# A change to a kernel

A Trainium2 kernel in Tile for eight cores. Each change is traced through the code before it is run; then its result is given, and at the end why.

## The inputs

From the reference program:

~~~python
kernel_name = 'mk_decoder_preln_d1_seqx_r4_e6a87b'
~~~

The reference program's inputs, by name, type and shape, before any split over the cores:

~~~text
x: bfloat16 [4, 512, 512]
ctx_2048: bfloat16 [4, 512, 512]
L0_attn_Wk: bfloat16 [512, 512]
L0_attn_Wv: bfloat16 [512, 512]
L0_attn_Wr: bfloat16 [512, 512]
L0_attn_Wo: bfloat16 [512, 512]
L0_attn_tm_k: bfloat16 [1, 1, 512]
L0_attn_tm_v: bfloat16 [1, 1, 512]
L0_attn_tm_r: bfloat16 [1, 1, 512]
L0_attn_time_decay: bfloat16 [512]
L0_attn_time_first: bfloat16 [512]
L0_attn_ln_g: bfloat16 [512]
L0_attn_ln_b: bfloat16 [512]
L0_xattn_w: bfloat16 [512]
L0_xattn_u: bfloat16 [512]
L0_ffn_gate_w: bfloat16 [1408, 512]
L0_ffn_up_w: bfloat16 [1408, 512]
L0_ffn_down_w: bfloat16 [512, 1408]
L0_ffn_gate_s: bfloat16 [1408]
L0_ffn_up_s: bfloat16 [1408]
L0_ffn_down_s: bfloat16 [512]
~~~

## The kernel

This version passes the check below.

~~~python
import numpy as np
from concourse import mybir
import concourse.bass as bass
from concourse import masks
A = mybir.AluOpType
F = mybir.ActivationFunctionType
F32 = mybir.dt.float32
BF = mybir.dt.bfloat16
GROUPS = [list(range(8))]
P, C, T, NJ, H = 128, 4, 256, 11, 128
IS, IH, HS = 176, 88, 64
EPS = 1e-5
BIG = 1.0e38
SHIFT = 20.0
def input_shard_spec():
    tok = (("core_a", "core_b"), "hbm", None)
    every = ("core_a", "core_b", "hbm")
    return {"x": tok, "ctx_2048": tok, "L0_ffn_gate_w": (every, None), "L0_ffn_up_w": (every, None),
            "L0_ffn_down_w": (every, None), "L0_ffn_gate_s": (every,), "L0_ffn_up_s": (every,),
            "L0_ffn_down_s": (every,)}
def kernel(tc, ins, outs):
    nc = tc.nc
    ve, sc, gp, pe, sp = nc.vector, nc.scalar, nc.gpsimd, nc.tensor, nc.sync
    table = np.zeros((8, P, 4), np.float32)
    for r in range(8):
        odd = float(r % 2)
        table[r, :, 0] = odd
        table[r, :, 1] = 1.0 - odd
        table[r, :, 2] = (odd - 1.0) * BIG
    table = nc.inline_tensor(table, name="parity_table")
    iota = nc.inline_tensor(np.tile(np.concatenate([np.arange(T), np.arange(H - 1, -1, -1)]).astype(np.float32), (P, 1)), name="step_table")
    with tc.sbuf_pool(name="sb", bufs=1) as sb, \
            tc.psum_pool(name="bk", bufs=5) as bkp, tc.psum_pool(name="tp", bufs=2) as tpp, tc.psum_pool(name="jk", bufs=1) as jkp, \
            tc.manual_schedule():
        shared = {"y2": "kb", "rd2": "rd", "e1": "d1", "e1v": "d2", "x2": "s1", "z3": "kbu",
                  "k2": "PL", "xc3": "xc1", "sq3": "sq1", "hdn": "nWk", "sg": "nWv", "ev": "xx", "dgc": "nWr", "rowmax": "mn", "junk2": "rl", "G": "xmWr", "lnd": "nWv2",
                  "or10": "tWk", "or11": "tWv"}
        def bank(shape=(P, C, H), dt=F32):
            return bkp.tile(list(shape), dt, name="bk", tag="bk")
        def tp(shape, dt):
            return tpp.tile(list(shape), dt, name="tp", tag="tp")
        def st(shape, dt, name, tag=None):
            return sb.tile(list(shape), dt, name=name, tag=tag or shared.get(name, name))
        hsl = [slice(0, H), slice(H, T)]
        jkw = st([P, 512], BF, "jkw")
        jk = jkp.tile([P, 512], F32, name="jk")
        gp.memset(jkw[:], 0.0)
        def keep_warm(n):
            for _ in range(n):
                pe.matmul(jk[:], jkw[:, 0:P], jkw[:], start=True, stop=True)
        def exchange(dst, src):
            with tc.collective(replica_groups=GROUPS, shared_outs=[dst[:]], sems=1) as cc:
                n = cc.remote_dma_broadcast_einops(dst[:], src, remote_sem=cc.sems[0], repeat="R p f -> S p R f")
                cc.wait_inc(cc.sems[0], n, acquire=[dst[:]])
        xt = st([P, 2, 512], BF, "xt")
        xv = ins["x"][0].rearrange("(a p) d -> a p d", p=P)
        wn = {n: st([P, C, 512], BF, "n" + n) for n in ("Wk", "Wv", "Wr", "Wo")}
        def wload(n):
            sp.dma_start(out=wn[n][:], in_=ins["L0_attn_" + n].rearrange("(m p) d -> p m d", p=P))
        pr1 = st([12, P], BF, "pr1")
        names = ("L0_attn_time_first", "L0_attn_ln_g", "L0_attn_ln_b", "L0_xattn_w", "L0_xattn_u")
        pr2 = st([4 * len(names), P], BF, "pr2")
        pr3 = st([4, IH], BF, "pr3")
        pr4 = st([1, HS], BF, "pr4")
        col = {n.split("_", 1)[1]: 4 * i for i, n in enumerate(names)}
        def pload(eng, i):
            eng.dma_start(out=pr2[4 * i:4 * i + 4, :], in_=ins[names[i]].rearrange("(c p) -> c p", p=P))
        par = st([P, 4], F32, "par")
        steps = st([P, T + H], F32, "steps")
        rsteps = steps[:, T:T + H]
        ct = st([P, 2, 512], BF, "ct")
        gsn = st([IH, 2, 512], BF, "gsn")
        usn = st([IH, 2, 512], BF, "usn")
        dsn = st([HS, NJ * P], BF, "dsn")
        sp.dma_start(out=xt[:, 0, :], in_=xv[0])
        sc.dma_start(out=xt[:, 1, :], in_=xv[1])
        for i, n in enumerate(("L0_attn_tm_k", "L0_attn_tm_v", "L0_attn_tm_r")):
            sp.dma_start(out=pr1[4 * i:4 * i + 4, :], in_=ins[n][0].rearrange("a (c p) -> (a c) p", p=P))
        wload("Wk")
        sp.dma_start(out=pr3[0:2, :], in_=ins["L0_ffn_gate_s"].rearrange("(a p) -> a p", p=IH))
        sp.dma_start(out=pr3[2:4, :], in_=ins["L0_ffn_up_s"].rearrange("(a p) -> a p", p=IH))
        sp.dma_start(out=pr4[:], in_=ins["L0_ffn_down_s"].rearrange("(a p) -> a p", p=HS))
        wload("Wv")
        pid_a = sc.partition_id()
        sc.dma_start(out=par[:], in_=table[bass.ds(pid_a, 1), :, :].rearrange("a p f -> (a p) f"))
        sp.dma_start(out=steps[:], in_=iota[:, :])
        slot = (ve.partition_id() // 2) * 2
        ident = st([P, P], BF, "ident")
        ones = st([P, P], BF, "ones")
        eps = st([P, 1], F32, "eps")
        nhalf = st([P, 1], F32, "nhalf")
        zero = st([P, 1], F32, "zero")
        masks.make_identity(nc, ident[:])
        gp.memset(ones[:], 1.0 / 512.0)
        gp.memset(eps[:], EPS)
        gp.memset(nhalf[:], -0.5)
        gp.memset(zero[:], 0.0)
        for i in range(len(names)):
            pload(gp, i)
        warm = st([P, 1], F32, "warm")
        sc.activation(warm[:], zero[:], F.Exp)
        bst = st([P, 2, 6], F32, "bst")
        mv = st([P, 2, 2], F32, "mv")
        v0 = st([P, 2], F32, "v0")
        rs0 = st([P, 2], F32, "rs0")
        xn = st([P, 2, 512], BF, "xn")
        tm = st([P, 12], F32, "tm")
        tmi = st([P, 3 * C], F32, "tmi")
        keep_warm(8)
        tp1 = bank([P, 12], BF)
        pe.transpose(tp1[:], pr1[:], ident[0:12, 0:12])
        sc.copy(tm[:], tp1[:])
        for a in range(2):
            ve.bn_stats(bst[:, a, :], xt[:, a, :])
            ve.bn_aggr(mv[:, a, :], bst[:, a, :])
            ve.tensor_scalar(v0[:, a:a + 1], mv[:, a, 1:2], EPS, None, A.add)
            gp.tensor_tensor(rs0[:, a:a + 1], v0[:, a:a + 1], nhalf[:], A.pow)
        nmu = st([P, 2], F32, "nmu")
        for a in range(2):
            ve.tensor_scalar(xn[:, a, :], xt[:, a, :], mv[:, a, 0:1], rs0[:, a:a + 1], A.subtract, A.mult)
            if a == 0:
                ve.tensor_scalar(tmi[:], tm[:], -1.0, 1.0, A.mult, A.add)
                ve.tensor_scalar(nmu[:], mv[:, :, 0], -1.0, None, A.mult)
        xcen = st([P, 2, 512], BF, "xcen")
        def xcenter(a):
            gp.tensor_scalar(xcen[:, a, :], xt[:, a, :], 1.0, nmu[:, a:a + 1], A.mult, A.add)
        xcenter(0)
        ptx = [bank([P, C, H], BF), bank([P, C, H], BF)]
        def xtrans(a):
            for c in range(C):
                pe.transpose(ptx[a][:, c, :], xn[:, a, c * P:(c + 1) * P], ident[:])
        wt = {n: st([P, C, 512], BF, "t" + n) for n in ("Wk", "Wv", "Wr", "Wo")}
        def wtrans(n, h):
            pt = tp([P, 2, 512], BF)
            for q in range(2):
                c = 2 * h + q
                for m in range(C):
                    pe.transpose(pt[:, q, m * P:(m + 1) * P], wn[n][:, m, c * P:(c + 1) * P], ident[:])
            return pt
        def wevac(n, h, pt, copy):
            copy(wt[n][:, 2 * h:2 * h + 2, :], pt[:])
        xx = st([P, C, T], BF, "xx")
        xs = st([P, C, T], BF, "xs")
        hs = st([P, C], BF, "hs")
        hr = st([P, 8, C], BF, "hr")
        xm = {n: [st([P, C, T], BF, "m%d%s" % (i, n)) for i in range(2)] for n in ("Wv", "Wr")}
        def mix(n, i, o):
            src, scale = ((xx, tm), (xs, tmi))[i]
            for c in range(C):
                gp.tensor_scalar(xm[n][i][:, c, :], src[:, c, :], scale[:, o + c:o + c + 1], 0.0, A.mult, A.add)
        xtrans(0)
        ve.tensor_copy(xx[:, :, hsl[0]], ptx[0][:])
        ve.tensor_copy(xs[:, :, 1:H + 1], ptx[0][:])
        xtrans(1)
        ve.tensor_copy(hs[:], ptx[1][:, :, H - 1])
        ve.tensor_copy(xx[:, :, hsl[1]], ptx[1][:])
        ve.tensor_copy(xs[:, :, H + 1:T], ptx[1][:, :, 0:H - 1])
        exchange(hr, hs[:])
        gp.memset(wn["Wr"][0:1, 0, 0:2], 0.0)
        gp.memset(wn["Wo"][0:1, 0, 0:2], 0.0)
        gp.memset(gsn[0:1, 0, 0:2], 0.0)
        gp.memset(ct[0:1, 0, 0:2], 0.0)
        wload("Wr")
        wload("Wo")
        sp.dma_start(out=gsn[:], in_=ins["L0_ffn_gate_w"].rearrange("(a p) d -> p a d", p=IH))
        sp.dma_start(out=usn[:], in_=ins["L0_ffn_up_w"].rearrange("(a p) d -> p a d", p=IH))
        sp.dma_start(out=dsn[:], in_=ins["L0_ffn_down_w"][:, :])
        xcenter(1)
        mix("Wv", 0, 4)
        sp.dma_start(out=ct[:], in_=ins["ctx_2048"][0].rearrange("(a p) d -> p a d", p=P))
        wk2 = st([P, C, 512], BF, "wk2")
        pq = st([P, 20], F32, "pq")
        fs = st([P, 5], F32, "fs")
        tp2 = bank([P, 25], BF)
        pe.transpose(tp2[:, 0:20], pr2[:], ident[0:20, 0:20])
        pe.transpose(tp2[0:IH, 20:24], pr3[:], ident[0:4, 0:4])
        pe.transpose(tp2[0:HS, 24:25], pr4[:], ident[0:1, 0:1])
        def ctrans(n, c, new):
            pt = new([P, 512], BF)
            for m in range(C):
                pe.transpose(pt[:, m * P:(m + 1) * P], wn[n][:, m, c * P:(c + 1) * P], ident[:])
            return pt
        def ve_scale(dst, c, pt, sk, o):
            ve.tensor_scalar(dst[:, c, :], pt[:], sk[:, o + c:o + c + 1], None, A.mult)
        def sc_scale(dst, c, pt, sk, o):
            sc.mul(dst[:, c, :], pt[:], sk[:, o + c:o + c + 1])
        kps = [bank([P, 2, T]), bank([P, 2, T])]
        def kmm(ps, w, rhs, c, first, last, ms=range(C)):
            for m in ms:
                pe.matmul(ps[m // 2][:, m % 2, :], w[:, c, m * P:(m + 1) * P], rhs[:, c, :], start=first and m % 2 == 0, stop=last and m % 2 == 1)
        wk = wt["Wk"]
        order = (0, 2, 1, 3)
        pk = {}
        for c in order:
            pk[c] = ctrans("Wk", c, tp if c in (0, 2) else bank)
        ve_scale(wk, 0, pk[0], tm, 0)
        sc_scale(wk, 2, pk[2], tm, 0)
        ve_scale(wk, 1, pk[1], tm, 0)
        sc_scale(wk, 3, pk[3], tm, 0)
        ve_scale(wk2, 0, pk[0], tmi, 0)
        sc_scale(wk2, 2, pk[2], tmi, 0)
        ve_scale(wk2, 1, pk[1], tmi, 0)
        ve_scale(wk2, 3, pk[3], tmi, 0)
        ve.tensor_scalar(xs[:, :, 0], hr[:, bass.ds(slot, 1), :].rearrange("p a f -> p (a f)"), par[:, 0:1], None, A.mult)
        for c in order:
            kmm(kps, wk, xx, c, c == 0, False)
        mix("Wv", 1, 4)
        mix("Wr", 0, 8)
        sc.copy(pq[:], tp2[:, 0:20])
        sc.copy(fs[0:IH, 0:4], tp2[0:IH, 20:24])
        sc.copy(fs[0:HS, 4:5], tp2[0:HS, 24:25])
        def prms(n, k=C):
            return pq[:, col[n]:col[n] + k]
        kb = st([P, C, T], BF, "kb")
        for m2 in range(2):
            for i, c in enumerate((0, 1, 3, 2)):
                kmm(kps, wk2, xs, c, False, i == 3, (2 * m2, 2 * m2 + 1))
        hgb = st([P, 2 * C], F32, "hgb")
        uu = st([P, 2, C], F32, "uu")
        ew = st([P, C], F32, "ew")
        eu = st([P, C], F32, "eu")
        G = st([P, C, T], BF, "G")
        Gr = st([P, C, H], BF, "Gr")
        g128 = st([P, C], F32, "g128")
        def wcol(c):
            return pq[:, col["xattn_w"] + c:col["xattn_w"] + c + 1]
        sc.activation(ew[:], prms("xattn_w"), F.Exp)
        sc.copy(kb[:, 0:2, :], kps[0][:])
        sc.copy(kb[:, 2:4, :], kps[1][:])
        wv = [wtrans("Wv", 0), wtrans("Wv", 1)]
        wevac("Wv", 0, wv[0], sc.copy)
        wevac("Wv", 1, wv[1], sc.copy)
        dgf = st([IH, 4, IH], BF, "dgf")
        gp.tensor_tensor(dgf[:], ident[0:IH, 0:IH].unsqueeze(1).to_broadcast([IH, 4, IH]),
                         fs[0:IH, 0:4].unsqueeze(2).to_broadcast([IH, 4, IH]), A.mult)
        def proj(n):
            ps = [bank([P, 2, T]), bank([P, 2, T])]
            for i in range(2):
                for c in range(C):
                    kmm(ps, wt[n], xm[n][i], c, i == 0 and c == 0, i == 1 and c == C - 1)
            return ps
        vps = proj("Wv")
        PL = st([P, C, T], BF, "PL")
        for c in range(C):
            ve.tensor_tensor_scan(PL[:, c, :], zero[:, 0:1].to_broadcast([P, T]), kb[:, c, :], -BIG, A.add, A.max)
        mE = st([P, C], F32, "mE")
        mR = st([P, 8, C], F32, "mR")
        nmE = st([P, C], F32, "nmE")
        ve.tensor_copy(mE[:], PL[:, :, T - 1])
        ve.tensor_scalar(nmE[:], PL[:, :, T - 1], -1.0, None, A.mult)
        exchange(mR, mE[:])
        mix("Wr", 1, 8)
        wr = [wtrans("Wr", 0), wtrans("Wr", 1)]
        kbu = st([P, C, T], BF, "kbu")
        gp.tensor_tensor(kbu[:], kb[:], prms("attn_time_first").unsqueeze(2).to_broadcast([P, C, T]), A.add)
        vb = st([P, C, T], BF, "vb")
        ve.tensor_scalar(uu[:, 0, :], prms("xattn_u"), -60.0, 85.0, A.max, A.min)
        ve.tensor_scalar(hgb[:], pq[:, col["attn_ln_g"]:col["attn_ln_g"] + 2 * C], 0.5, None, A.mult)
        ve.tensor_scalar(uu[:, 1, :], uu[:, 0, :], 0.0, 0.5, A.max, A.mult)
        ve.tensor_scalar(uu[:, 1, :], uu[:, 1, :], -SHIFT, None, A.add)
        wmean = st([P, C], F32, "wmean")
        wmeanb = st([P, C], BF, "wmeanb")
        woc = st([P, C, 512], BF, "woc")
        def wo_mean():
            pm = bank([P, C])
            for c in range(C):
                for m in range(C):
                    pe.matmul(pm[:, c:c + 1], wn["Wo"][:, m, c * P:(c + 1) * P], ones[:, 0:1], start=c == 0 and m == 0, stop=c == C - 1 and m == C - 1)
            return pm
        def wo_unit(h):
            pt = wtrans("Wo", h)
            for q in range(2):
                c = 2 * h + q
                sc.activation(woc[:, c, :], pt[:, q, :], F.Identity, bias=wmean[:, c:c + 1])
        f2l = st([P, C, T], BF, "f2l")
        cE = st([P, 2, C], F32, "cE")
        cR = st([P, 8, 2 * C], F32, "cR")
        junk = st([P, C, T], BF, "junk", "xs")
        for c in range(C):
            sc.activation(f2l[:, c, :], kb[:, c, :], F.Exp, bias=nmE[:, c:c + 1], accum_out=cE[:, 1, c:c + 1])
        wevac("Wr", 0, wr[0], sc.copy)
        for m2 in range(2):
            sc.copy(vb[:, 2 * m2:2 * m2 + 2, :], vps[m2][:])
        dgd = st([HS, HS], BF, "dgd")
        gl, ul, dl = st([P, C, IS], BF, "gl"), st([P, C, IS], BF, "ul"), st([P, NJ, HS], BF, "dl")
        def share(src, dst, o):
            for h in range(2):
                pt = tp([P, 2, IS], F32)
                for q in range(2):
                    c = 2 * h + q
                    for a in range(2):
                        pe.matmul(pt[:, q, a * IH:(a + 1) * IH], src[:, a, c * P:(c + 1) * P], dgf[:, o + a, :], start=True, stop=True)
                sc.copy(dst[:, 2 * h:2 * h + 2, :], pt[:])
        def share_down():
            for j0, j1 in ((0, 8), (8, NJ)):
                pt = tp([P, j1 - j0, HS], F32)
                for j in range(j0, j1):
                    pe.matmul(pt[:, j - j0, :], dsn[:, j * P:(j + 1) * P], dgd[:], start=True, stop=True)
                sc.copy(dl[:, j0:j1, :], pt[:])
        def share_g():
            share(gsn, gl, 0)
            share(usn, ul, 2)
        mc = st([P, C], F32, "mc")
        ve.tensor_scalar(mc[:], mR[:, bass.ds(slot, 1), :].rearrange("p a f -> p (a f)"), par[:, 0:1], par[:, 2:3], A.mult, A.add)
        PP = st([P, C, T], BF, "PP")
        PS1 = st([P, C, T], BF, "PS1")
        for c in range(C):
            ve.tensor_scalar(PP[:, c, :], PL[:, c, :], mc[:, c:c + 1], None, A.max)
        ve.tensor_copy(PS1[:, :, 0], mc[:])
        d2 = st([P, C, T], BF, "d2")
        ve.tensor_tensor(d2[:], kb[:], PP[:], A.subtract)
        ve.tensor_copy(PS1[:, :, 1:T], PP[:, :, 0:T - 1])
        f2 = st([P, C, T], BF, "f2")
        sc.activation(f2[:], d2[:], F.Exp)
        d1 = st([P, C, T], BF, "d1")
        ve.tensor_tensor(d1[:], PS1[:], PP[:], A.subtract)
        wevac("Wr", 1, wr[1], ve.tensor_copy)
        f1 = st([P, C, T], BF, "f1")
        sc.activation(f1[:], d1[:], F.Exp)
        rps = proj("Wr")
        pm_wo = wo_mean()
        keep_warm(4)
        s1 = st([P, C, T], BF, "s1")
        for c in range(C):
            ve.tensor_tensor_reduce(out=junk[:, c, :], in0=f2l[:, c, :], in1=vb[:, c, :], scale=1.0, scalar=0.0,
                                    op0=A.mult, op1=A.add, accum_out=cE[:, 0, c:c + 1])
        exchange(cR, cE[:].rearrange("p a c -> p (a c)"))
        ve.tensor_tensor(s1[:], kbu[:], PS1[:], A.subtract)
        f2v = st([P, C, T], BF, "f2v")
        rl = st([P, C, T], BF, "rl")
        mn = st([P, C, T], BF, "mn")
        ve.tensor_scalar(mn[:], s1[:], 0.0, None, A.min)
        ve.tensor_scalar(rl[:], s1[:], 0.0, None, A.max)
        th = st([P, C, T], BF, "th")
        eb = st([P, C, T], BF, "eb")
        ea = st([P, C, T], BF, "ea")
        sc.activation(eb[:], mn[:], F.Exp)
        sc.activation(ea[:], rl[:], F.Exp, scale=-1.0)
        sc.mul(wmean[:], pm_wo[:], -1.0)
        sc.copy(wmeanb[:], pm_wo[:])
        for m2 in range(2):
            sc.activation(th[:, 2 * m2:2 * m2 + 2, :], rps[m2][:], F.Tanh, scale=0.5)
        sc.preload_act_table_set("natural_log_exp_and_others")
        ev = st([P, C, T], BF, "ev")
        gT, uT, dT = st([P, C, 8, IS], BF, "gT"), st([P, C, 8, IS], BF, "uT"), st([P, 8, NJ, HS], BF, "dT")
        def gather(dst, src):
            with tc.collective(replica_groups=GROUPS, shared_outs=[dst[:]], sems=1) as cc:
                inc = sum(cc.remote_dma_broadcast_einops(dst[:, c, :, :], src[:, c, :], remote_sem=cc.sems[0], repeat="R p i -> S p R i")
                          for c in range(C))
                cc.wait_inc(cc.sems[0], inc, acquire=[dst[:]])
        sc.activation(eu[:], uu[:, 0, :], F.Exp)
        deu = st([P, C, P], BF, "deu")
        def evh(h):
            gp.tensor_tensor(ev[:, :, hsl[h]], eb[:, :, hsl[h]], vb[:, :, hsl[h]], A.mult)
        ab0 = st([P, 2 * C], F32, "ab0")
        cs = cR[:, bass.ds(slot, 1), :].rearrange("p a f -> p (a f)")
        AA = st([P, C, T + 2], BF, "AA")
        BB = st([P, C, T + 2], BF, "BB")
        ve.tensor_scalar(ab0[:], cs, par[:, 0:1], None, A.mult)
        ve.tensor_scalar(ab0[:, C:], ab0[:, C:], par[:, 1:2], None, A.add)
        ve.tensor_copy(AA[:, :, 0], ab0[:, 0:C])
        ve.tensor_copy(BB[:, :, 0], ab0[:, C:])
        def scan1(S, val, o, h):
            for c in range(C):
                init = ab0[:, o + c:o + c + 1] if h == 0 else S[:, c, H:H + 1]
                ve.tensor_tensor_scan(S[:, c, 1 + h * H:1 + h * H + H], f1[:, c, hsl[h]], val[:, c, hsl[h]], init, A.mult, A.add)
        gr = st([P, C, T], BF, "gr")
        br = st([P, C, T], BF, "br")
        def gains():
            for c in range(C):
                gp.tensor_scalar(br[:, c, :], th[:, c, :], hgb[:, C + c:C + c + 1], hgb[:, C + c:C + c + 1], A.mult, A.add)
            for c in range(C):
                gp.tensor_scalar(gr[:, c, :], th[:, c, :], hgb[:, c:c + 1], hgb[:, c:c + 1], A.mult, A.add)
        y = st([P, C, T], BF, "y")
        den = st([P, C, T], BF, "den", "m1Wv")
        num = st([P, C, T], BF, "num", "m0Wr")
        lnd = st([P, C, T], F32, "lnd")
        rd = st([P, C, T], BF, "rd")
        pden, pnum = [None] * 2, [None] * 2
        def den1(h):
            ve.tensor_tensor(den[:, :, hsl[h]], ea[:, :, hsl[h]], BB[:, :, hsl[h]], A.mult)
            pden[h] = bank()
            for c in range(C):
                pe.matmul(pden[h][:, c, :], ident[:], eb[:, c, hsl[h]], start=True, stop=False)
                pe.matmul(pden[h][:, c, :], ident[:], den[:, c, hsl[h]], start=False, stop=True)
            sc.activation(lnd[:, :, hsl[h]], pden[h][:], F.Ln)
            sc.activation(rd[:, :, hsl[h]], lnd[:, :, hsl[h]], F.Exp, scale=-1.0)
        def num1(h):
            ve.tensor_tensor(num[:, :, hsl[h]], ea[:, :, hsl[h]], AA[:, :, hsl[h]], A.mult)
            pnum[h] = bank()
            for c in range(C):
                pe.matmul(pnum[h][:, c, :], ident[:], ev[:, c, hsl[h]], start=True, stop=False)
                pe.matmul(pnum[h][:, c, :], ident[:], num[:, c, hsl[h]], start=False, stop=True)
        def y1(h):
            ve.tensor_tensor(y[:, :, hsl[h]], pnum[h][:], rd[:, :, hsl[h]], A.mult)
        class Norm:
            def __init__(self, src, name):
                self.src = src
                self.xc = st([P, C, T], BF, "xc" + name)
                self.sq = st([P, C, T], BF, "sq" + name)
                self.lv = st([P, T], F32, "lv" + name)
                self.rs = st([P, 1, T], BF, "rs" + name)
                self.ps = [None, None]
            def mean(self, h):
                self.ps[h] = bank([P, 2, H])
                for c in range(C):
                    pe.matmul(self.ps[h][:, 0, :], ones[:], self.src[:, c, hsl[h]], start=c == 0, stop=c == C - 1)
            def center(self, h):
                s = hsl[h]
                ve.tensor_tensor(self.xc[:, :, s], self.src[:, :, s], self.ps[h][:, 0:1, :].to_broadcast([P, C, H]), A.subtract)
            def var(self, h):
                s = hsl[h]
                ve.tensor_tensor(self.sq[:, :, s], self.xc[:, :, s], self.xc[:, :, s], A.mult)
                if self.ps[h] is None:
                    self.ps[h] = bank([P, 2, H])
                for c in range(C):
                    pe.matmul(self.ps[h][:, 1, :], ones[:], self.sq[:, c, s], start=c == 0, stop=c == C - 1)
                sc.activation(self.lv[:, s], self.ps[h][:, 1, :], F.Ln, bias=eps[:])
                sc.activation(self.rs[:, 0, s], self.lv[:, s], F.Exp, scale=-0.5)
            def rsb(self, h):
                return self.rs[:, :, hsl[h]].to_broadcast([P, C, H])
        n1 = Norm(y, "1")
        n2 = Norm(None, "2")
        rw = st([P, C, T], BF, "rw")
        x1c = [None, None]
        def x1start(h, lst, w, xr, ps):
            lst[h] = ps
            for m in range(C):
                pe.matmul(lst[h][:, m, :], xr[:, h, m * P:(m + 1) * P], ident[:], start=m == 0, stop=False)
                for c in range(C):
                    pe.matmul(lst[h][:, m, :], w[:, c, m * P:(m + 1) * P], br[:, c, hsl[h]], start=False, stop=False)
        def x1end(h, lst, w):
            for m in range(C):
                for c in range(C):
                    pe.matmul(lst[h][:, m, :], w[:, c, m * P:(m + 1) * P], rw[:, c, hsl[h]], start=False, stop=m == C - 1 and c == C - 1)
        def gain(h):
            ve.tensor_tensor(rw[:, :, hsl[h]], n1.xc[:, :, hsl[h]], gr[:, :, hsl[h]], A.mult)
        def rw1(h):
            s = hsl[h]
            ve.tensor_tensor(rw[:, :, s], rw[:, :, s], n1.rsb(h), A.mult)
            x1end(h, x1c, woc)
            sc.copy(n2.xc[:, :, s], x1c[h][:])
        k2 = st([P, C, T], BF, "k2")
        def kk(h):
            ve.tensor_tensor(k2[:, :, hsl[h]], n2.xc[:, :, hsl[h]], n2.rsb(h), A.mult)
        v2 = st([P, C, T], BF, "v2")
        def exchange_dt():
            with tc.collective(replica_groups=GROUPS, shared_outs=[dT[:]], sems=1) as cc:
                n = cc.remote_dma_broadcast_einops(dT[:].rearrange("p r j i -> p r (j i)"), dl[:].rearrange("p j i -> p (j i)"),
                                                   remote_sem=cc.sems[0], repeat="R p i -> S p R i")
                cc.wait_inc(cc.sems[0], n, acquire=[dT[:]])
        mu1 = st([P, 2], F32, "mu1")
        def mu(h):
            pm = bank([P, 1])
            for i, t in enumerate((br, rw)):
                for c in range(C):
                    pe.matmul(pm[:], t[:, c, hsl[h]], wmeanb[:, c:c + 1], start=i == 0 and c == 0, stop=i == 1 and c == C - 1)
            ve.tensor_tensor(mu1[:, h:h + 1], pm[:], nmu[:, h:h + 1], A.subtract)
        evh(0)
        evh(1)
        gains()
        scan1(BB, f2, C, 0)
        den1(0)
        ve.tensor_tensor(f2v[:], f2[:], vb[:], A.mult)
        keep_warm(3)
        scan1(AA, f2v, 0, 0)
        num1(0)
        wo_unit(0)
        wo_unit(1)
        scan1(BB, f2, C, 1)
        y1(0)
        n1.mean(0)
        den1(1)
        scan1(AA, f2v, 0, 1)
        n1.center(0)
        num1(1)
        n1.var(0)
        gain(0)
        x1start(0, x1c, woc, xcen, bank())
        share(gsn, gl, 0)
        gather(gT, gl)
        y1(1)
        n1.mean(1)
        rw1(0)
        n1.center(1)
        n1.var(1)
        share(usn, ul, 2)
        gather(uT, ul)
        x1start(1, x1c, woc, xcen, bank())
        gain(1)
        n2.var(0)
        ptc = tp([P, C, T], BF)
        for a in range(2):
            for c in range(C):
                pe.transpose(ptc[:, c, a * P:(a + 1) * P], ct[:, a, c * P:(c + 1) * P], ident[:])
        sc.copy(v2[:], ptc[:])
        rw1(1)
        kk(0)
        gp.tensor_tensor(deu[:], ident[:].unsqueeze(1).to_broadcast([P, C, P]), eu[:].unsqueeze(2).to_broadcast([P, C, P]), A.mult)
        gp.tensor_tensor(dgd[:], ident[0:HS, 0:HS], fs[0:HS, 4:5].to_broadcast([HS, HS]), A.mult)
        m2E = st([P, 2, C], F32, "m2E")
        m2x = st([P, C], F32, "m2x")
        m2R = st([P, 8, C], F32, "m2R")
        b1 = st([P, 2, C], F32, "b1")
        e1 = st([P, C, T], BF, "e1")
        e1v = st([P, C, T], BF, "e1v")
        PQ = [[st([P, C, H + 2], BF, "PQ%d%d" % (i, h)) for h in range(2)] for i in range(2)]
        for i in range(2):
            gp.memset(PQ[i][0][:, :, 0:1], 0.0)
        rowmax = st([P, C, H], BF, "rowmax")
        def kmax(h, dst):
            ve.tensor_tensor(rowmax[:, :, 0:64], k2[:, :, h * H:h * H + 64], k2[:, :, h * H + 64:h * H + H], A.max)
            ve.tensor_tensor(rowmax[:, :, 64:96], rowmax[:, :, 0:32], rowmax[:, :, 32:64], A.max)
            ve.tensor_reduce(dst, rowmax[:, :, 64:96], mybir.AxisListType.X, A.max)
        def bias2(h):
            ve.scalar_tensor_tensor(b1[:, h, :], m2E[:, h, :], -1.0, uu[:, 1, :], A.mult, A.subtract)
        def e2(h):
            for c in range(C):
                sc.activation(e1[:, c, hsl[h]], k2[:, c, hsl[h]], F.Exp, bias=b1[:, h, c:c + 1])
        def ev2(h):
            ve.tensor_tensor(e1v[:, :, hsl[h]], e1[:, :, hsl[h]], v2[:, :, hsl[h]], A.mult)
        def scan2(i, h):
            E = (e1v, e1)[i]
            for c in range(C):
                init = 0.0 if h == 0 else PQi[:, i, c:c + 1]
                ve.tensor_tensor_scan(PQ[i][h][:, c, 1:H + 1], ew[:, c:c + 1].to_broadcast([P, H]), E[:, c, hsl[h]], init, A.mult, A.add)
        PQi = st([P, 2, C], F32, "PQi")
        pqs = st([P, 2, C], F32, "pqs")
        pq2E = st([P, 2, C], F32, "pq2E")
        pq2R = st([P, 8, 2 * C], F32, "pq2R")
        fab = st([P, C], F32, "fab")
        n2p = [[None, None], [None, None]]
        def pe2(i, h):
            n2p[i][h] = bank()
            for c in range(C):
                pe.matmul(n2p[i][h][:, c, :], deu[:, c, :], (e1v, e1)[i][:, c, hsl[h]], start=c == 0, stop=False)
                pe.matmul(n2p[i][h][:, c, :], ident[:], PQ[i][h][:, c, 0:H], start=False, stop=False)
        kmax(0, m2E[:, 0, :])
        bias2(0)
        e2(0)
        n2.var(1)
        sc.activation(g128[:], prms("xattn_w"), F.Exp, scale=float(H))
        for c in range(C):
            sc.activation(Gr[:, c, :], rsteps, F.Exp, scale=wcol(c))
        for c in range(C):
            sc.activation(G[:, c, :], steps[:, 0:T], F.Exp, scale=wcol(c))
        share_down()
        scan2(1, 0)
        ev2(0)
        kk(1)
        kmax(1, m2x[:])
        ve.tensor_tensor(m2E[:, 1, :], m2E[:, 0, :], m2x[:], A.max)
        bias2(1)
        exchange(m2R, m2E[:, 1, :])
        e2(1)
        dmab = st([P, C], F32, "dmab")
        ve.tensor_tensor(dmab[:], m2E[:, 0, :], m2E[:, 1, :], A.subtract)
        sc.activation(fab[:], dmab[:], F.Exp)
        scan2(0, 0)
        pe2(1, 0)
        pe2(0, 0)
        for i in range(2):
            ve.tensor_tensor(PQi[:, i, :], PQ[i][0][:, :, H], fab[:], A.mult)
        ev2(1)
        junk2 = st([P, C, H], BF, "junk2")
        for i in range(2):
            for c in range(C):
                ve.tensor_tensor_reduce(out=junk2[:, c, :], in0=(e1v, e1)[i][:, c, hsl[1]], in1=Gr[:, c, :], scale=1.0, scalar=0.0,
                                        op0=A.mult, op1=A.add, accum_out=pqs[:, i, c:c + 1])
        for i in range(2):
            ve.tensor_tensor(pq2E[:, i, :], PQi[:, i, :], g128[:], A.mult)
        ve.tensor_tensor(pq2E[:], pq2E[:], pqs[:], A.add)
        exchange(pq2R, pq2E[:].rearrange("p a c -> p (a c)"))
        dm = st([P, 2, C], F32, "dm")
        fac = st([P, 2, C], F32, "fac")
        for h in range(2):
            ve.tensor_tensor(dm[:, h, :], m2R[:, bass.ds(slot, 1), :].rearrange("p a f -> p (a f)"), m2E[:, h, :], A.subtract)
        sc.activation(fac[:], dm[:], F.Exp)
        for i in range(2):
            ve.tensor_copy(PQ[i][1][:, :, 0], PQi[:, i, :])
        for h in range(2):
            mu(h)
        pqc = st([P, 2, 2, C], F32, "pqc")
        def carry(h):
            for i in range(2):
                ve.scalar_tensor_tensor(pqc[:, h, i, :], pq2R[:, bass.ds(slot, 1), i * C:(i + 1) * C].rearrange("p a f -> p (a f)"),
                                        par[:, 0:1], fac[:, h, :], A.mult, A.mult)
        dgc = st([P, 2, 2, C, P], BF, "dgc")
        x2 = st([P, C, T], BF, "x2")
        y2 = st([P, C, T], BF, "y2")
        lnd2 = st([P, C, T], F32, "lnd2", "lnd")
        rd2 = st([P, C, T], BF, "rd2")
        def dmul(eng, h, i, c):
            if eng is sc:
                sc.mul(dgc[:, h, i, c, :], ident[:], pqc[:, h, i, c:c + 1])
            else:
                ve.tensor_scalar(dgc[:, h, i, c, :], ident[:], pqc[:, h, i, c:c + 1], None, A.mult)
        def fix_den(h):
            for c, eng in ((0, ve), (2, sc), (1, ve), (3, sc)):
                dmul(eng, h, 1, c)
            for n, c in enumerate((0, 2, 1, 3)):
                pe.matmul(n2p[1][h][:, c, :], dgc[:, h, 1, c, :], G[:, c, hsl[h]], start=False, stop=n == 3)
            sc.activation(lnd2[:, :, hsl[h]], n2p[1][h][:], F.Ln)
            sc.activation(rd2[:, :, hsl[h]], lnd2[:, :, hsl[h]], F.Exp, scale=-1.0)
        def fix_num(h):
            for c in range(C):
                dmul(ve, h, 0, c)
                pe.matmul(n2p[0][h][:, c, :], dgc[:, h, 0, c, :], G[:, c, hsl[h]], start=False, stop=c == C - 1)
        n3 = Norm(x2, "3")
        z3 = st([P, C, T], BF, "z3")
        def yy(h):
            s = hsl[h]
            ve.tensor_tensor(y2[:, :, s], n2p[0][h][:], rd2[:, :, s], A.mult)
        def xx2(h):
            s = hsl[h]
            ve.tensor_tensor(x2[:, :, s], y2[:, :, s], n2.xc[:, :, s], A.add)
            n3.mean(h)
        def zz(h):
            ve.tensor_tensor(z3[:, :, hsl[h]], n3.xc[:, :, hsl[h]], n3.rsb(h), A.mult)
        exchange_dt()
        keep_warm(10)
        carry(0)
        fix_den(0)
        fix_num(0)
        scan2(1, 1)
        keep_warm(4)
        yy(0)
        xx2(0)
        carry(1)
        keep_warm(2)
        pe2(1, 1)
        n3.center(0)
        n3.var(0)
        scan2(0, 1)
        fix_den(1)
        keep_warm(2)
        pe2(0, 1)
        zz(0)
        fix_num(1)
        hdn = st([P, NJ, T], BF, "hdn")
        sg = st([P, NJ, T], BF, "sg")
        groups = ((0, 4), (4, 8), (8, NJ))
        def gateup(a, g):
            s = hsl[a]
            j0, j1 = groups[g]
            k = j1 - j0
            bks = []
            held[a, g] = bks
            for w in (gT, uT):
                bkt = bank()
                for j in range(j0, j1):
                    for c in range(C):
                        pe.matmul(bkt[:, j - j0, :], w[:, c, :, :].rearrange("p r i -> p (r i)")[:, j * P:(j + 1) * P], z3[:, c, s], start=c == 0, stop=c == C - 1)
                bks.append(bkt)
        def act(a, g):
            s = hsl[a]
            j0, j1 = groups[g]
            k = j1 - j0
            bks = held[a, g]
            sc.activation(sg[:, j0:j1, s], bks[0][:, 0:k, :], F.Silu)
            ve.tensor_tensor(hdn[:, j0:j1, s], bks[1][:, 0:k, :], sg[:, j0:j1, s], A.mult)
        held = {}
        def down(a, cut):
            s = hsl[a]
            w = 512 // cut
            outc = [st([P, 8, w], BF, "or%d%d" % (a, b)) for b in range(cut)]
            with tc.collective(replica_groups=GROUPS, shared_outs=[o[:] for o in outc], sems=cut) as cc:
                inc = []
                op = [tp([P, w], F32) for _ in range(cut)]
                for b in range(cut):
                    for c in range(b * C // cut, (b + 1) * C // cut):
                        pe.matmul(op[b][:, c * P - b * w:(c + 1) * P - b * w], x2[:, c, s], ident[:], start=c == b * C // cut, stop=False)
                    for j in range(8):
                        pe.matmul(op[b][:], hdn[:, j, s], dT[:, b * 8 // cut:(b + 1) * 8 // cut, j, :], start=False, stop=False)
                for b in range(cut):
                    for j in range(8, NJ):
                        pe.matmul(op[b][:], hdn[:, j, s], dT[:, b * 8 // cut:(b + 1) * 8 // cut, j, :], start=False, stop=j == NJ - 1)
                    ob = st([P, w], BF, "ob%d%d" % (a, b))
                    ve.tensor_scalar(ob[:], op[b][:], mu1[:, a:a + 1], None, A.add)
                    inc.append(cc.remote_dma_broadcast_einops(outc[b][:], ob[:], remote_sem=cc.sems[b], repeat="R p f -> S p R f"))
                for b in range(cut):
                    cc.wait_inc(cc.sems[b], inc[b], acquire=[outc[b][:]])
            dst = outs[0][:, :, :].flatten().rearrange("(r a p b d) -> a b p r d", r=8, a=2, p=P, b=cut)
            for b in range(cut):
                sp.dma_start(out=dst[a, b], in_=outc[b][:])
        gateup(0, 0)
        yy(1)
        xx2(1)
        n3.center(1)
        gateup(0, 1)
        n3.var(1)
        act(0, 0)
        gateup(0, 2)
        zz(1)
        act(0, 1)
        act(0, 2)
        down(0, 1)
        for g in range(3):
            gateup(1, g)
            act(1, g)
        down(1, 2)
~~~

## The check

Each version is built for the chip and then run in the instruction-level simulator with its race detector on. The run must end, and the outputs must be finite and agree with the reference within bounds. A version can fail by a data race, a semaphore race, a deadlock, NaN or inf, wrong values, a read of memory that it has not written, or a refusal by the build. The simulator fills memory that was never written with NaN and refuses most reads of bytes that still belong to an earlier tile. Tile gives a tile its slot at its first write; tiles of one tag take their slots in the order in which the code first writes them, while other ready work may be reordered; a deadlock over slots is found when the kernel is built.

## Change 1, to the kernel above

~~~diff
--- before.py
+++ after.py
@@ -93,6 +93,8 @@
         masks.make_identity(nc, ident[:])
         gp.memset(ones[:], 1.0 / 512.0)
         gp.memset(eps[:], EPS)
+        unit = st([P, P], BF, "unit")
+        gp.memset(unit[:], 1.0)
         gp.memset(nhalf[:], -0.5)
         gp.memset(zero[:], 0.0)
         for i in range(len(names)):
@@ -130,8 +132,8 @@
             for c in range(C):
                 pe.transpose(ptx[a][:, c, :], xn[:, a, c * P:(c + 1) * P], ident[:])
         wt = {n: st([P, C, 512], BF, "t" + n) for n in ("Wk", "Wv", "Wr", "Wo")}
-        def wtrans(n, h):
-            pt = tp([P, 2, 512], BF)
+        def wtrans(n, h, new=tp):
+            pt = new([P, 2, 512], BF)
             for q in range(2):
                 c = 2 * h + q
                 for m in range(C):
@@ -143,7 +145,8 @@
         xs = st([P, C, T], BF, "xs")
         hs = st([P, C], BF, "hs")
         hr = st([P, 8, C], BF, "hr")
-        xm = {n: [st([P, C, T], BF, "m%d%s" % (i, n)) for i in range(2)] for n in ("Wv", "Wr")}
+        xm = {"Wv": [st([P, C, T], BF, "m0Wv")], "Wr": [st([P, C, T], BF, "m%dWr" % i) for i in range(2)]}
+        diff = st([P, C, T], BF, "diff")
         def mix(n, i, o):
             src, scale = ((xx, tm), (xs, tmi))[i]
             for c in range(C):
@@ -166,7 +169,6 @@
         sp.dma_start(out=usn[:], in_=ins["L0_ffn_up_w"].rearrange("(a p) d -> p a d", p=IH))
         sp.dma_start(out=dsn[:], in_=ins["L0_ffn_down_w"][:, :])
         xcenter(1)
-        mix("Wv", 0, 4)
         sp.dma_start(out=ct[:], in_=ins["ctx_2048"][0].rearrange("(a p) d -> p a d", p=P))
         wk2 = st([P, C, 512], BF, "wk2")
         pq = st([P, 20], F32, "pq")
@@ -202,10 +204,14 @@
         ve_scale(wk2, 1, pk[1], tmi, 0)
         ve_scale(wk2, 3, pk[3], tmi, 0)
         ve.tensor_scalar(xs[:, :, 0], hr[:, bass.ds(slot, 1), :].rearrange("p a f -> p (a f)"), par[:, 0:1], None, A.mult)
+        ve.tensor_tensor(diff[:], xx[:], xs[:], A.subtract)
+        for c in range(C):
+            ve.tensor_scalar(diff[:, c, :], diff[:, c, :], tm[:, 4 + c:5 + c], None, A.mult)
+        ve.tensor_tensor(xm["Wv"][0][:], diff[:], xs[:], A.add)
         for c in order:
             kmm(kps, wk, xx, c, c == 0, False)
-        mix("Wv", 1, 4)
         mix("Wr", 0, 8)
+        mix("Wr", 1, 8)
         sc.copy(pq[:], tp2[:, 0:20])
         sc.copy(fs[0:IH, 0:4], tp2[0:IH, 20:24])
         sc.copy(fs[0:HS, 4:5], tp2[0:HS, 24:25])
@@ -235,10 +241,12 @@
                          fs[0:IH, 0:4].unsqueeze(2).to_broadcast([IH, 4, IH]), A.mult)
         def proj(n):
             ps = [bank([P, 2, T]), bank([P, 2, T])]
-            for i in range(2):
+            k = len(xm[n])
+            for i in range(k):
                 for c in range(C):
-                    kmm(ps, wt[n], xm[n][i], c, i == 0 and c == 0, i == 1 and c == C - 1)
+                    kmm(ps, wt[n], xm[n][i], c, i == 0 and c == 0, i == k - 1 and c == C - 1)
             return ps
+        wr = [wtrans("Wr", 0, bank), wtrans("Wr", 1, bank)]
         vps = proj("Wv")
         PL = st([P, C, T], BF, "PL")
         for c in range(C):
@@ -249,15 +257,12 @@
         ve.tensor_copy(mE[:], PL[:, :, T - 1])
         ve.tensor_scalar(nmE[:], PL[:, :, T - 1], -1.0, None, A.mult)
         exchange(mR, mE[:])
-        mix("Wr", 1, 8)
-        wr = [wtrans("Wr", 0), wtrans("Wr", 1)]
+        wevac("Wr", 0, wr[0], ve.tensor_copy)
+        wevac("Wr", 1, wr[1], ve.tensor_copy)
+        rps = proj("Wr")
         kbu = st([P, C, T], BF, "kbu")
         gp.tensor_tensor(kbu[:], kb[:], prms("attn_time_first").unsqueeze(2).to_broadcast([P, C, T]), A.add)
         vb = st([P, C, T], BF, "vb")
-        ve.tensor_scalar(uu[:, 0, :], prms("xattn_u"), -60.0, 85.0, A.max, A.min)
-        ve.tensor_scalar(hgb[:], pq[:, col["attn_ln_g"]:col["attn_ln_g"] + 2 * C], 0.5, None, A.mult)
-        ve.tensor_scalar(uu[:, 1, :], uu[:, 0, :], 0.0, 0.5, A.max, A.mult)
-        ve.tensor_scalar(uu[:, 1, :], uu[:, 1, :], -SHIFT, None, A.add)
         wmean = st([P, C], F32, "wmean")
         wmeanb = st([P, C], BF, "wmeanb")
         woc = st([P, C, 512], BF, "woc")
@@ -268,7 +273,7 @@
                     pe.matmul(pm[:, c:c + 1], wn["Wo"][:, m, c * P:(c + 1) * P], ones[:, 0:1], start=c == 0 and m == 0, stop=c == C - 1 and m == C - 1)
             return pm
         def wo_unit(h):
-            pt = wtrans("Wo", h)
+            pt = wo[h]
             for q in range(2):
                 c = 2 * h + q
                 sc.activation(woc[:, c, :], pt[:, q, :], F.Identity, bias=wmean[:, c:c + 1])
@@ -278,7 +283,6 @@
         junk = st([P, C, T], BF, "junk", "xs")
         for c in range(C):
             sc.activation(f2l[:, c, :], kb[:, c, :], F.Exp, bias=nmE[:, c:c + 1], accum_out=cE[:, 1, c:c + 1])
-        wevac("Wr", 0, wr[0], sc.copy)
         for m2 in range(2):
             sc.copy(vb[:, 2 * m2:2 * m2 + 2, :], vps[m2][:])
         dgd = st([HS, HS], BF, "dgd")
@@ -314,32 +318,32 @@
         sc.activation(f2[:], d2[:], F.Exp)
         d1 = st([P, C, T], BF, "d1")
         ve.tensor_tensor(d1[:], PS1[:], PP[:], A.subtract)
-        wevac("Wr", 1, wr[1], ve.tensor_copy)
         f1 = st([P, C, T], BF, "f1")
         sc.activation(f1[:], d1[:], F.Exp)
-        rps = proj("Wr")
         pm_wo = wo_mean()
-        keep_warm(4)
+        wo = [wtrans("Wo", 0), wtrans("Wo", 1)]
+        keep_warm(6)
+        sc.mul(wmean[:], pm_wo[:], -1.0)
+        sc.copy(wmeanb[:], pm_wo[:])
+        th = st([P, C, T], BF, "th")
+        for m2 in range(2):
+            sc.activation(th[:, 2 * m2:2 * m2 + 2, :], rps[m2][:], F.Tanh, scale=0.5)
         s1 = st([P, C, T], BF, "s1")
         for c in range(C):
             ve.tensor_tensor_reduce(out=junk[:, c, :], in0=f2l[:, c, :], in1=vb[:, c, :], scale=1.0, scalar=0.0,
                                     op0=A.mult, op1=A.add, accum_out=cE[:, 0, c:c + 1])
         exchange(cR, cE[:].rearrange("p a c -> p (a c)"))
+        f2v = st([P, C, T], BF, "f2v")
+        gp.tensor_tensor(f2v[:], f2[:], vb[:], A.mult)
         ve.tensor_tensor(s1[:], kbu[:], PS1[:], A.subtract)
-        f2v = st([P, C, T], BF, "f2v")
         rl = st([P, C, T], BF, "rl")
         mn = st([P, C, T], BF, "mn")
         ve.tensor_scalar(mn[:], s1[:], 0.0, None, A.min)
         ve.tensor_scalar(rl[:], s1[:], 0.0, None, A.max)
-        th = st([P, C, T], BF, "th")
         eb = st([P, C, T], BF, "eb")
         ea = st([P, C, T], BF, "ea")
         sc.activation(eb[:], mn[:], F.Exp)
         sc.activation(ea[:], rl[:], F.Exp, scale=-1.0)
-        sc.mul(wmean[:], pm_wo[:], -1.0)
-        sc.copy(wmeanb[:], pm_wo[:])
-        for m2 in range(2):
-            sc.activation(th[:, 2 * m2:2 * m2 + 2, :], rps[m2][:], F.Tanh, scale=0.5)
         sc.preload_act_table_set("natural_log_exp_and_others")
         ev = st([P, C, T], BF, "ev")
         gT, uT, dT = st([P, C, 8, IS], BF, "gT"), st([P, C, 8, IS], BF, "uT"), st([P, 8, NJ, HS], BF, "dT")
@@ -352,15 +356,21 @@
         deu = st([P, C, P], BF, "deu")
         def evh(h):
             gp.tensor_tensor(ev[:, :, hsl[h]], eb[:, :, hsl[h]], vb[:, :, hsl[h]], A.mult)
+        ve.tensor_scalar(uu[:, 0, :], prms("xattn_u"), -60.0, 85.0, A.max, A.min)
+        ve.tensor_scalar(hgb[:], pq[:, col["attn_ln_g"]:col["attn_ln_g"] + 2 * C], 0.5, None, A.mult)
+        ve.tensor_scalar(uu[:, 1, :], uu[:, 0, :], 0.0, 0.5, A.max, A.mult)
+        ve.tensor_scalar(uu[:, 1, :], uu[:, 1, :], -SHIFT, None, A.add)
+        abc = st([P, 2 * C], F32, "abc")
+        gp.memset(abc[:, 0:C], 0.0)
+        ve.tensor_copy(abc[:, C:], par[:, 1:2].to_broadcast([P, C]))
         ab0 = st([P, 2 * C], F32, "ab0")
         cs = cR[:, bass.ds(slot, 1), :].rearrange("p a f -> p (a f)")
         AA = st([P, C, T + 2], BF, "AA")
         BB = st([P, C, T + 2], BF, "BB")
-        ve.tensor_scalar(ab0[:], cs, par[:, 0:1], None, A.mult)
-        ve.tensor_scalar(ab0[:, C:], ab0[:, C:], par[:, 1:2], None, A.add)
-        ve.tensor_copy(AA[:, :, 0], ab0[:, 0:C])
-        ve.tensor_copy(BB[:, :, 0], ab0[:, C:])
+        ve.scalar_tensor_tensor(ab0[:], cs, par[:, 0:1], abc[:], A.mult, A.add)
         def scan1(S, val, o, h):
+            if h == 0:
+                ve.tensor_copy(S[:, :, 0], ab0[:, o:o + C])
             for c in range(C):
                 init = ab0[:, o + c:o + c + 1] if h == 0 else S[:, c, H:H + 1]
                 ve.tensor_tensor_scan(S[:, c, 1 + h * H:1 + h * H + H], f1[:, c, hsl[h]], val[:, c, hsl[h]], init, A.mult, A.add)
@@ -372,7 +382,7 @@
             for c in range(C):
                 gp.tensor_scalar(gr[:, c, :], th[:, c, :], hgb[:, c:c + 1], hgb[:, c:c + 1], A.mult, A.add)
         y = st([P, C, T], BF, "y")
-        den = st([P, C, T], BF, "den", "m1Wv")
+        den = st([P, C, T], BF, "den", "diff")
         num = st([P, C, T], BF, "num", "m0Wr")
         lnd = st([P, C, T], F32, "lnd")
         rd = st([P, C, T], BF, "rd")
@@ -417,6 +427,19 @@
                     pe.matmul(self.ps[h][:, 1, :], ones[:], self.sq[:, c, s], start=c == 0, stop=c == C - 1)
                 sc.activation(self.lv[:, s], self.ps[h][:, 1, :], F.Ln, bias=eps[:])
                 sc.activation(self.rs[:, 0, s], self.lv[:, s], F.Exp, scale=-0.5)
+            def var_col(self, h):
+                s = hsl[h]
+                ve.tensor_tensor(self.sq[:, :, s], self.xc[:, :, s], self.xc[:, :, s], A.mult)
+                pc = tp([P, 1], F32)
+                for c in range(C):
+                    pe.matmul(pc[:], self.sq[:, c, s], ones[:, 0:1], start=c == 0, stop=c == C - 1)
+                vc = st([P, 2], F32, "vcol")
+                ve.tensor_scalar(vc[:, 0:1], pc[:], EPS, None, A.add)
+                gp.tensor_tensor(vc[:, 1:2], vc[:, 0:1], nhalf[:], A.pow)
+                dg = st([P, P], BF, "dgv")
+                ve.tensor_scalar(dg[:], ident[:], vc[:, 1:2], None, A.mult)
+                self.rp = tp([P, 1, H], F32)
+                pe.matmul(self.rp[:, 0, :], unit[:], dg[:], start=True, stop=True)
             def rsb(self, h):
                 return self.rs[:, :, hsl[h]].to_broadcast([P, C, H])
         n1 = Norm(y, "1")
@@ -456,36 +479,38 @@
                 for c in range(C):
                     pe.matmul(pm[:], t[:, c, hsl[h]], wmeanb[:, c:c + 1], start=i == 0 and c == 0, stop=i == 1 and c == C - 1)
             ve.tensor_tensor(mu1[:, h:h + 1], pm[:], nmu[:, h:h + 1], A.subtract)
+        gp.tensor_tensor(dgd[:], ident[0:HS, 0:HS], fs[0:HS, 4:5].to_broadcast([HS, HS]), A.mult)
         evh(0)
         evh(1)
         gains()
         scan1(BB, f2, C, 0)
         den1(0)
-        ve.tensor_tensor(f2v[:], f2[:], vb[:], A.mult)
         keep_warm(3)
         scan1(AA, f2v, 0, 0)
         num1(0)
         wo_unit(0)
         wo_unit(1)
+        x1start(0, x1c, woc, xcen, bank())
+        share(gsn, gl, 0)
+        gather(gT, gl)
         scan1(BB, f2, C, 1)
         y1(0)
         n1.mean(0)
+        share(usn, ul, 2)
+        gather(uT, ul)
         den1(1)
         scan1(AA, f2v, 0, 1)
         n1.center(0)
         num1(1)
         n1.var(0)
+        share_down()
+        exchange_dt()
         gain(0)
-        x1start(0, x1c, woc, xcen, bank())
-        share(gsn, gl, 0)
-        gather(gT, gl)
         y1(1)
         n1.mean(1)
         rw1(0)
         n1.center(1)
         n1.var(1)
-        share(usn, ul, 2)
-        gather(uT, ul)
         x1start(1, x1c, woc, xcen, bank())
         gain(1)
         n2.var(0)
@@ -497,7 +522,6 @@
         rw1(1)
         kk(0)
         gp.tensor_tensor(deu[:], ident[:].unsqueeze(1).to_broadcast([P, C, P]), eu[:].unsqueeze(2).to_broadcast([P, C, P]), A.mult)
-        gp.tensor_tensor(dgd[:], ident[0:HS, 0:HS], fs[0:HS, 4:5].to_broadcast([HS, HS]), A.mult)
         m2E = st([P, 2, C], F32, "m2E")
         m2x = st([P, C], F32, "m2x")
         m2R = st([P, 8, C], F32, "m2R")
@@ -542,9 +566,6 @@
         sc.activation(g128[:], prms("xattn_w"), F.Exp, scale=float(H))
         for c in range(C):
             sc.activation(Gr[:, c, :], rsteps, F.Exp, scale=wcol(c))
-        for c in range(C):
-            sc.activation(G[:, c, :], steps[:, 0:T], F.Exp, scale=wcol(c))
-        share_down()
         scan2(1, 0)
         ev2(0)
         kk(1)
@@ -556,6 +577,8 @@
         dmab = st([P, C], F32, "dmab")
         ve.tensor_tensor(dmab[:], m2E[:, 0, :], m2E[:, 1, :], A.subtract)
         sc.activation(fab[:], dmab[:], F.Exp)
+        for c in range(C):
+            sc.activation(G[:, c, :], steps[:, 0:T], F.Exp, scale=wcol(c))
         scan2(0, 0)
         pe2(1, 0)
         pe2(0, 0)
@@ -617,7 +640,6 @@
             n3.mean(h)
         def zz(h):
             ve.tensor_tensor(z3[:, :, hsl[h]], n3.xc[:, :, hsl[h]], n3.rsb(h), A.mult)
-        exchange_dt()
         keep_warm(10)
         carry(0)
         fix_den(0)
@@ -688,11 +710,11 @@
         xx2(1)
         n3.center(1)
         gateup(0, 1)
-        n3.var(1)
         act(0, 0)
+        n3.var_col(1)
         gateup(0, 2)
-        zz(1)
         act(0, 1)
+        ve.tensor_tensor(z3[:, :, hsl[1]], n3.xc[:, :, hsl[1]], n3.rp[:].to_broadcast([P, C, H]), A.mult)
         act(0, 2)
         down(0, 1)
         for g in range(3):
~~~

### Trace

1. Hunks in order.
 - `unit`: new [P,P] BF tile, gp memset 1.0.
 - `wtrans(n, h, new=tp)`: the pool becomes selectable.
 - `xm["Wv"]`: one tile instead of two; new tile `diff`.
 - Early `mix("Wv", 0, 4)` removed.
 - After the write of `xs[:, :, 0]`: three Vector steps build `xm["Wv"][0]`; `mix("Wr", 1, 8)` comes up.
 - `proj`: loops `k = len(xm[n])`; `wr` uses tag "bk", before `vps`.
 - After `exchange(mR, mE[:])`: both `wevac` on ve, then `rps`; the four lines writing `uu` and `hgb` are removed there.
 - `wo_unit` reads `wo[h]`; the old `wevac` lines go.
 - `wo` on tag "tp"; `keep_warm(6)`; `wmean`, `wmeanb`, `th` come up; `f2v` moves to gp.
 - After `def evh`: the `uu`/`hgb` lines reappear; new `abc`; `ab0` in one instruction; the column-0 copy moves into `scan1`.
 - `den` takes tag "diff".
 - `var_col` is new: two "tp" banks, tiles `vcol` and `dgv`.
 - `dgd`, `x1start(0)`, shares, gathers, `share_down`, `exchange_dt` move earlier; `G` moves later.
 - The tail uses `n3.var_col(1)` and multiplies by `n3.rp`.

2. Value mix. `diff = xx - xs`, times `tm[:, 4 + c:5 + c]`, plus `xs`, equals xx·t + xs·(1−t). `tm` columns 4..7 are v, since `pr1[4 * i:...]` fills k, v, r. Column 0 of `xs` is written by the line above; columns 1..128 and 129..255 by the two copies. The in-place scaling overlaps its input exactly. With k=1, `kmm` gets first at c=0 and last at c=3, and each [P,2,T] F32 tile fills one 2 KiB bank, so the m%2==0 start clears it once. Sound.

3. Do five "bk" slots suffice around `wr`? `kps` (2) is freed by the `sc.copy(kb...)` lines, `tp2` by the `fs` copies, and pk[1], pk[3] by the scale lines, all issued earlier. Then wr0, wr1, vps0, vps1 make 4. rps0 takes the fifth; rps1 needs a wr slot, freed by `wevac("Wr", ...)` on ve. That evacuation waits only on transposes issued before `vps`, and rps needs `wt["Wr"]` anyway. `pm_wo` takes the other wr slot. There is no cycle.

4. "tp" slots: wv0 and wv1 are freed by `wevac("Wv", ...)`. wo0 and wo1 hold both until `wo_unit(0)` and `wo_unit(1)`. The next "tp" writer is `share(gsn, gl, 0)`, which is issued after them. `wmean` is written by `sc.mul` before `wo_unit` reads it. Closed by that order.

5. The moved block. The lines
 `ve.tensor_scalar(uu[:, 0, :], prms("xattn_u"), -60.0, 85.0, A.max, A.min)` and its followers now stand after `def evh`. Which reads of `uu` and `hgb` lie between the old and the new place? `hgb` is read in `gains()`, called far below: fine. `uu[:, 1, :]` is read in `bias2`, also below. `uu[:, 0, :]` is read by
 `sc.activation(eu[:], uu[:, 0, :], F.Exp)`, which stands directly after the `gather` definition and before `deu = st(...)`.

6. Is that activation moved by any hunk? The hunk that inserts the `uu` lines starts with the context `deu = st([P, C, P], BF, "deu")`, `def evh(h):` and its body; the insertion follows that body. The `eu` line is just above `deu` and appears in no hunk with a minus or plus. So in the changed text the order is: `sc.activation(eu[:], uu[:, 0, :], F.Exp)`, then `deu`, then `def evh`, then the first write of `uu`. It executes immediately, not inside a function.

7. Does anything else write `uu` sooner? `uu = st([P, 2, C], F32, "uu")` only names the tile; its tag "uu" is its own and is not in `shared`. The only writers are the three moved `ve.tensor_scalar` lines. Tile takes dependences from the traced order, so a read traced before a write becomes a write-after-read: the later write waits for the read, never the reverse. The activation reads 16 bytes per partition that nothing has written, in a tile that has no slot yet, since a slot comes at the first write. This holds on every schedule. Downstream `eu` feeds `deu`, then `pe2`, so the contents would matter.

8. `ab0`: `(cs * par[:, 0:1]) + abc`, with `abc` 0 in columns 0..3 and `par[:, 1:2]` in 4..7, equals the two old lines. Both halves of `abc` are written above the read. `scan1` at h=0 writes column 0 of S before `den1(0)` or `num1(0)` reads columns 0..127.

9. Banks in the middle: x1c0 and n1.ps0 are live at `n1.mean(0)`; `y1(0)`, just above it, frees pnum0; with pden1 and pnum1 the count is 4. `x1start(0)` needs `br` from `gains()` and `woc` from `wo_unit`, both issued before it. `dgd` is written before `share_down`. Nothing sticks.

10. `den` on tag "diff": the last reader of `diff` is the add into `xm["Wv"][0]`, long before `den1(0)`. Sizes agree at 2048 bytes. `G` is first read in `fix_den`, after its new place.

11. `var_col(1)`: `sq` [128 channels, 128 tokens] against `ones[:, 0:1]` gives a token column; EPS, power −0.5 on gp from SBUF `vc`, diagonal `dg`, and `unit` spreads it to rows, so `rp` holds the value of token n in column n. The product with `n3.xc` has one PSUM input, which the PSUM page of the Trainium skill permits on VectorE. `pc` and `rp` fill the two "tp" slots, before `down` asks for any. PE waits for `dg`, which follows `act(0, 0)` on ve, and that needs only `gateup(0, 0)`; no cycle.

12. Space: one 2048-byte tile replaces another; growth is about 550 bytes. The sum is skipped.

13. Weighing. The arithmetic, the slots and the new norm hold. The certain fault is the `eu` activation, which now precedes the only writer of `uu`. The forecast is a read of unwritten memory, caught at that read, either when the tile without a slot is traced or when the simulator reaches it; NaN through `eu` would be the second form of the same fault.

Verdict before the run: it reads memory that it has not written, or goes out of bounds (chance of passing: 4 in 100).

### Result

The version read memory that it had not written, or went out of bounds.

~~~text
concourse.bass_interp.WorkerFailure: Worker process crashed during simulation: 1 (exit code 1), 2 (exit code 1), 3 (exit code 1), 5 (exit code 1), 6 (exit code 1), 7 (exit code 1), 8 (exit code 1)
Worker 1 raised RuntimeError: Attempt to read data for sbuf tensor uu_329 (id: 54) accessed memory that's uninitialized
(The other workers' errors are in this exception's `raised`, and on stderr.)
~~~

## Trying a fix

Steps 6 and 7 found it: the message's sbuf tensor uu_329 is the tile `uu`, whose only read above the moved writers is the `eu` activation. Moving that one line below the writers keeps their new place; `hgb` has no such early read.

~~~diff
--- before.py
+++ after.py
@@ -353,5 +353,4 @@
                           for c in range(C))
                 cc.wait_inc(cc.sems[0], inc, acquire=[dst[:]])
-        sc.activation(eu[:], uu[:, 0, :], F.Exp)
         deu = st([P, C, P], BF, "deu")
         def evh(h):
@@ -361,4 +360,5 @@
         ve.tensor_scalar(uu[:, 1, :], uu[:, 0, :], 0.0, 0.5, A.max, A.mult)
         ve.tensor_scalar(uu[:, 1, :], uu[:, 1, :], -SHIFT, None, A.add)
+        sc.activation(eu[:], uu[:, 0, :], F.Exp)
         abc = st([P, 2 * C], F32, "abc")
         gp.memset(abc[:, 0:C], 0.0)
~~~

The clamp now writes `uu[:, 0, :]` before the activation reads it, and `deu`, the only reader of `eu`, is still traced later. ScalarE waits there for four short Vector steps, none of which needs later ScalarE work, so no cycle arises. No tile or bank is added. What remains is a second fault hidden behind the first, in the earlier collectives, the reordered banks or `var_col`; the recounts of these found none. Chance of passing: 87 in 100.

The patched version passed the check.

The patched version passed, which confirms in the simulator that the order of these lines was the only fault the check met; it was not run on a chip. The patch cures the fault and gives up no part of the change. The forecast's "ScalarE waits there for four short Vector steps" is too many: the activation reads `uu[:, 0, :]`, which the first step alone writes. No other place to mend shows.

## Why change 1 failed

The rule is the order of the lines in the code: a dependence follows it, so a read traced above the first write of its tile gets no wait that could make it follow that write. The rule rests on how Tile traces dependences, and the run bears it out. Before the change the three `uu` lines stood right after `vb = st([P, C, T], BF, "vb")`, far above the activation.

A chip would be harmed too (not run): the activation would take the exponential of leftover SBUF bytes into `eu`, then through `deu` into the matmuls of `pe2`.

The trace in hindsight. Steps 5 to 7 decided it, and they hold. Step 13 left open whether the fault would show at tracing or in simulation; the message places it during simulation. One count was checked again: step 12 says "growth is about 550 bytes". Per partition `unit` adds 256, `dgv` 256, `abc` 32 and `vcol` 32 (its 8 bytes are padded to 32), which is 576, so the figure is slightly low; `diff` replaces "m1Wv" at 2048 each. Step 9's "the count is 4" omits nothing that is live after `y1(0)`: x1c0, n1.ps0, pden1, pnum1. The pass of the patched version settles, for the simulator, the doubts about the five "bk" slots, the two "tp" slots and `var_col`. No step rested on left-out lines.

To carry over. When writes are moved down, or a read is moved up, look for every read of the same tiles that now stands above the write it needs, statements between function definitions included, since those run where they stand.
